# Adaptive-layernorm block with linear attention, gated GELU residual and block-quantized feed-forward

A Trainium2 kernel in raw Bass, and a series of changes to it. Each change is traced through the code, then its result is given.

The kernel walks NCH = NB * CB chunks of TT = 4 token tiles. The tensor engine computes K, V and Q products for chunk j and transposes for chunk j + 1 while, one batch behind, it runs attention output, `transpose_x` and the feed-forward product for chunk i = j - CB; a closing loop handles the last batch, which has no new chunk beside it. The scalar engine applies exp, log and GELU and writes the high parts of split operands, the vector engine writes the low parts, sums, norms and quantization, gpsimd does gates, rstd, dequantization and final adds, and the sync engine moves data. PSUM holds `qkv_ps`, `ta_ps`, `tx_ps` and `o_ps`; in the last batch `OUT_BANKS` reuses `qkv_ps` and `ta_ps[0]` for attention output. Every cross-engine order is a counted semaphore, and those in `from_start` are counted from an offset of `START`.

## The inputs

The reference program's inputs, by name, type and shape:

~~~text
L0_attn_x: float32 [4, 2048, 512]
L0_attn_Wq: float32 [512, 512]
L0_attn_bq: float32 [512]
L0_attn_Wk: float32 [512, 512]
L0_attn_bk: float32 [512]
L0_attn_Wv: float32 [512, 512]
L0_attn_bv: float32 [512]
L0_attn_Wo: float32 [512, 512]
L0_attn_bo: float32 [512]
L0_ffn_weight: float32 [512, 512]
L0_ffn_bias: float32 [512]
L0_c: float32 [4, 512]
L0_wmod: float32 [512, 3072]
~~~

## The kernel

This version passes the check below. Parts that the changes do not touch are left out, as marked.

~~~python
from contextlib import ExitStack
import concourse.bass as bass
from concourse import mybir
def adaln_block(nc, x, wq, wk, wv, wo, wffn, wmod, c_t, bq_t, bk_t, bv_t, bo, bffn, out):
    f32 = mybir.dt.float32
    f32r = mybir.dt.float32r
    fp8 = mybir.dt.float8e4
    ALU = mybir.AluOpType
    ACT = mybir.ActivationFunctionType
    AX = mybir.AxisListType.X
    P = 128
    NB, S, D = x.shape
    KB = D // P
    TT = 4
    CT = TT * P
    CB = S // CT
    NCH = NB * CB
    BLK = 32
    NBLK = D // BLK
    LN_EPS = 1e-5
    ATT_EPS = 1e-6
    AMAX_TO_S64 = 64.0 / 7.5
    S64_MIN = 64.0 * 1e-30
    X_CAP = 2.0 ** 60
    LN_EXP_SET = "natural_log_exp_and_others"
    GELU_SET = "gelu_apprx_tanh_and_others"
    K_, V_, Q_ = range(3)
# ... lines 28 to 35 left out
    rows_dram = nc.dram_tensor("mod_rows", (NB, 5, D), f32, kind="Internal").ap()
    ctx = ExitStack()
    with ctx:
        def sb(name, shape, dt=f32):
            return ctx.enter_context(nc.sbuf_tensor(name, shape, dt))
        def sem(name):
            return ctx.enter_context(nc.semaphore(name))
# ... lines 43 to 80 left out
        vea = sb("vea", [P, TT])
        rsa = sb("rsa", [P, TT])
        mhalf = sb("mhalf", [P, TT])
        k_acc = sb("k_acc", [P, KB, CB])
        kv_acc = sb("kv_acc", [P, KB, CB])
        ks = sb("ks", [P, KB])
        kse = sb("kse", [P, KB])
        kmx = sb("kmx", [P, KB])
        rk = sb("rk", [P, KB])
        kv = sb("kv", [P, KB])
        na = sb("na", [P, KB])
        st6b = sb("st6b", [P, TT, 6])
        mvb = sb("mvb", [P, TT, 2])
        veb = sb("veb", [P, TT])
        rsb = sb("rsb", [P, TT])
        amax = sb("amax", [P, TT, NBLK])
        s64 = sb("s64", [P, TT, NBLK])
        r64 = sb("r64", [P, TT, NBLK])
        qkv_ps = [ctx.enter_context(nc.psum_tensor(f"qkv_ps{i}", [P, CT], f32)) for i in range(3)]
        ta_ps = [ctx.enter_context(nc.psum_tensor(f"ta_ps{i}", [P, CT], f32)) for i in range(2)]
        tx_ps = ctx.enter_context(nc.psum_tensor("tx_ps", [P, CT], f32))
        o_ps = [ctx.enter_context(nc.psum_tensor(f"o_ps{i}", [P, D], f32)) for i in range(2)]
        WD_BANKS = [tx_ps, *o_ps, tx_ps]
        OUT_BANKS = [*qkv_ps, ta_ps[0]]
        SAW_BANKS = [*o_ps, tx_ps]
        SAW_ROOM = (h2[:, 0], h2[:, 1], ysc)
        MOD_ROWS = (GA, GB, SB, CB1)
        MOD_ROOM = ((2, q_ring[:, 1]), (5, q_ring[:, 2]), (3, ltb), (4, q_ring[:, 1]))
        c_ld, braw_ld, xa_ld, wo_ld, rows_ld = map(sem, ("c_ld", "braw_ld", "xa_ld", "wo_ld", "rows_ld"))
# ... lines 110 to 126 left out
        t_done = sem("t_done")
        hhi_ok, hlo_ok = sem("hhi_ok"), sem("hlo_ok")
        mm_done = sem("mm_done")
        ek_e, eq_e = sem("ek_e"), sem("eq_e")
        k_ok, v_ok, q_ok = sem("k_ok"), sem("v_ok"), sem("q_ok")
        kv_s = sem("kv_s")
        x_ok, ln_ok, r0_ok, t_ok, u_ok, uhi_ok = map(
            sem, ("x_ok", "ln_ok", "r0_ok", "t_ok", "u_ok", "uhi_ok"))
        gelu_ok, gg_ok = sem("gelu_ok"), sem("gg_ok")
        stb_ok = sem("stb_ok")
        rsb_ok = sem("rsb_ok")
        qn = sem("qn")
        xd_ok, x2b_ok, xhi_ok = map(sem, ("xd_ok", "x2b_ok", "xhi_ok"))
        START = 1
        r1_ok, ulo_ok, o_done, x2_ok, xt_done, xlo_ok, f_done, y_ok, fin_ok = from_start = [
            sem(s) for s in ("r1_ok", "ulo_ok", "o_done", "x2_ok", "xt_done", "xlo_ok", "f_done", "y_ok", "fin_ok")]
        block = ctx.enter_context(nc.Block())
        slot = lambda j: j & 1
        flat = "p k t -> p (k t)"
        passed = {e: sem(f"passed_{name}") for name, e in
                  (("sp", nc.sync), ("pool", nc.gpsimd), ("dve", nc.vector), ("act", nc.scalar))}
        def wait_apart(eng, s, value):
            eng.wait_ge(s, value)
            eng.sem_inc(passed[eng], 1)
        @block.sync
        def _(sp):
            def load_xa(j):
                wait_apart(sp, t_done, KB * (j + 1))
                sp.dma_start(xa[:, :, :], x_v[(j + 1) & (NCH - 1)]).then_inc(xa_ld, 16)
            def load_xb(i, t):
                sp.wait_ge(x2_ok, START + (TT * i + t - 1 if t >= 2 else TT * i))
                sp.dma_start(xb[:, t % 2, :], x_v[i][:, t, :]).then_inc(xb_ld[t % 2], 16)
            def store(i, t, gs):
                sp.wait_ge(fin_ok, START + TT * i + t + 1)
                sp.dma_start(out_v[i][:, t, :], xg[:, gs, t, :]).then_inc(out_st[t], 16)
            def load_rows(n):
                sp.wait_ge(fin_ok, START + TT * CB * n)
                sp.dma_start(rows[:, :, :], rows_dram[bass.ds(n, 1), :, :].rearrange("a r d -> a (r d)").to_broadcast([P, 5 * D])
                             ).then_inc(rows_ld, 16)
            sp.dma_start(ct[:, :, :], c_t).then_inc(c_ld, 16)
            sp.dma_start(xa[:, :, :], x_v[0]).then_inc(xa_ld, 16)
            sp.dma_start(q_ring[:, 3, :, :], wmod_v[1]).then_inc(wmod_ld[1], 16)
            sp.dma_start(q_ring[:, 0, :, :], w_v[0]).then_inc(w_ld[0], 16)
            sp.dma_start(g[:, :, :], wmod_v[0]).then_inc(wmod_ld[0], 16)
            for i in (1, 2):
                sp.dma_start(q_ring[:, i, :, :], w_v[i]).then_inc(w_ld[i], 16)
            for i, b in enumerate((bk_t, bv_t, bq_t)):
                sp.dma_start(b_raw[:, i, :], b).then_inc(braw_ld, 16)
            sp.dma_start(xb[0:64, 1, :], bo.to_broadcast([64, D])).then_inc(bo_ld, 16)
            sp.dma_start(xb[0:NB, 0, :], bffn.to_broadcast([NB, D])).then_inc(bf_ld, 16)
            def load_wmod(m):
                grp, room = MOD_ROOM[m]
                sp.dma_start(room[:, :, :], wmod_v[grp]).then_inc(wmod_ld[grp], 16)
            load_wmod(2)
            sp.wait_ge(casa_ok, 2)
            sp.dma_start(g[:, :, :], wffn_v).then_inc(wffn_ld, 16)
            load_xa(0)
            sp.dma_start(q_ring[:, 3, :, :], wo_v).then_inc(wo_ld, 16)
            for m in range(2):
                sp.wait_ge(w_lo_ok, m + 2)
                load_wmod(m)
            sp.wait_ge(row_ok, 1)
            load_wmod(3)
            sp.wait_ge(rows_fin, 1)
            sp.dma_start(rows_dram, rows[0:NB, :, :]).then_inc(rows_st, 16)
            with nc.sync.Fori(1, CB) as j:
                load_xa(j)
            sp.wait_ge(rows_st, 16)
            with nc.sync.Fori(1, NB) as n:
                load_rows(n - 1)
# ... lines 197 to 220 left out
            for t in range(TT):
                sp.wait_ge(out_st[t], 16 * (START + NCH))
        @block.tensor
        def _(pe):
            def product(psum, parts, start=True, stop=True):
                for m, (a, b) in enumerate(parts):
                    last = pe.matmul(psum, a, b, start=start and m == 0, stop=stop and m == len(parts) - 1)
                return last
            def split3(a_hi, a_lo, b_hi, b_lo):
                return [(a_hi, b_hi), (a_lo, b_hi), (a_hi, b_lo)]
            def transpose_a(j, kb):
                if kb == 0:
                    pe.wait_ge(xn_ok, TT * (j + 1))
                if not (isinstance(j, int) and j == 0 and kb < 2):
                    pe.wait_ge(hlo_ok, KB * j + kb - 1)
                for t in range(TT):
                    last = pe.transpose(ta_ps[kb % 2][:, t * P:(t + 1) * P], xa[:, t, kb * P:(kb + 1) * P], ident[:, :])
                last.then_inc(t_done, 1)
            def qkv(j, fb, which, hs=0):
                if not (isinstance(j, int) and j == 0 and fb == 0):
                    pe.wait_ge((k_ok, v_ok, q_ok)[which], KB * j + fb)
                f = slice(fb * P, (fb + 1) * P)
                for kb in range(KB):
                    if fb == 0 and which == K_:
                        pe.wait_ge(hhi_ok, KB * j + kb + 1)
                        pe.wait_ge(hlo_ok, KB * j + kb + 1)
                    last = product(qkv_ps[which][:, :], split3(w_hi[:, which, kb, f], w_lo[:, which, kb, f],
                                                               hu_hi[:, hs, kb, :], hu_lo[:, hs, kb, :]),
                                   start=kb == 0, stop=kb == KB - 1)
                last.then_inc(mm_done, 1)
            def attn_out(i, t, banks):
                if t == 0:
                    pe.wait_ge(uhi_ok, KB * (i + 1))
                    pe.wait_ge(ulo_ok, START + KB * (i + 1))
                k = slice(t * P, (t + 1) * P)
                product(banks[t][:, :],
                        [p for kb in range(KB) for p in split3(u_hi[:, kb, k], u_lo[:, kb, k],
                                                               wo_hi[:, kb, :], wo_lo[:, kb, :])]
                        + [(sel[:, :], bo_rows[:, :])]).then_inc(o_done, 1)
            def transpose_x(i, t):
                pe.wait_ge(xd_ok, TT * i + t + 1)
                pe.wait_ge(xlo_ok, START + TT * i + t)
                for kb in range(KB):
                    last = pe.transpose(tx_ps[:, kb * P:(kb + 1) * P], h2[:, t % 2, kb * P:(kb + 1) * P], ident[:, :])
                last.then_inc(xt_done, 1)
            def ffn(i, t):
                pe.wait_ge(xhi_ok, TT * i + t + 1)
                pe.wait_ge(xlo_ok, START + TT * i + t + 1)
                product(o_ps[t % 2][:, :],
                        [p for kb in range(KB) for p in split3(xd_hi[:, t % 2, kb, :], xd_lo[:, t % 2, kb, :],
                                                               wd_hi[:, kb, :], wd_lo[:, kb, :])]).then_inc(f_done, 1)
            def mod_row(psum, wm):
                for kb in range(KB):
                    last = pe.matmul(psum[0:NB, :], st[:, kb, :], wm[:, kb, :], start=kb == 0, stop=kb == KB - 1)
                return last
            def row_to_columns(m):
                for ob in range(KB):
                    col = (m * KB + ob) * NB
                    last = pe.transpose(tx_ps[:, col:col + NB], h2[0:NB, m, ob * P:(ob + 1) * P], ident[0:NB, 0:NB])
                last.then_inc(col_ok, 1)
            def late_row(m):
                grp, room = MOD_ROOM[m]
                pe.wait_ge(wmod_ld[grp], 16)
                if m >= 2:
                    pe.wait_ge(row_cp, m - 1)
                mod_row(o_ps[m % 2], room).then_inc(row_ok, 1)
            pe.wait_ge(silu_v, 3)
            pe.wait_ge(wmod_ld[1], 16)
            mod_row(o_ps[0], q_ring[:, 3]).then_inc(casa_ok, 1)
            pe.wait_ge(ident_ok, 2)
            transpose_a(0, 0)
# ... lines 292 to 294 left out
            pe.wait_ge(wmod_ld[0], 16)
            mod_row(o_ps[1], g).then_inc(casa_ok, 1)
            transpose_a(0, 2)
            transpose_a(0, 3)
            for fb in range(KB):
# ... lines 300 to 321 left out
                        for ob in range(KB):
                            col = (which * KB + ob) * 2 * NB
                            last = pe.transpose(ta_ps[0][:, col:col + 2 * NB],
                                                SAW_ROOM[which][0:2 * NB, ob * P:(ob + 1) * P],
                                                ident[0:2 * NB, 0:2 * NB])
                    last.then_inc(bias_ok, 1)
                late_row(fb)
                if fb == KB - 2:
                    pe.wait_ge(bias_cp, 6)
                    transpose_a(1, 0)
                    transpose_a(1, 1)
            pe.wait_ge(wd_q, 5 * TT)
            pe.wait_ge(row_cp, KB)
            for kb in range(KB):
                if kb == 3:
                    pe.wait_ge(wd_lo_ok, 1)
                for t in range(TT):
                    last = pe.transpose(WD_BANKS[kb][:, t * P:(t + 1) * P], g[:, t, kb * P:(kb + 1) * P], ident[:, :])
                last.then_inc(wd_t, 1)
            with nc.tensor.Fori(1, CB) as j:
                for fb in range(KB):
                    for which in (K_, V_, Q_):
                        if fb == KB - 1 and which == Q_:
                            transpose_a(j + 1, 2)
                            transpose_a(j + 1, 3)
                        qkv(j, fb, which, slot(j))
                    if fb == KB - 2:
                        transpose_a(j + 1, 0)
                        transpose_a(j + 1, 1)
            pe.wait_ge(wd_lo_ok, KB)
            pe.wait_ge(wo_hi_ok, 1)
            pe.wait_ge(wo_lo_ok, 1)
            pe.wait_ge(bo_lo_ok, 1)
            pe.wait_ge(sel_ok, 3)
            with nc.tensor.Fori(1, NB) as n:
                with nc.tensor.Fori(0, CB) as c:
                    j = n * CB + c
                    i = j - CB
                    def attn(t):
                        if t < 2:
                            pe.wait_ge(y_ok, START + (TT * i + t - 1 if t else TT * i))
                        else:
                            pe.wait_ge(gelu_ok, TT * i + t - 1)
                        attn_out(i, t, o_ps * 2)
                    def ffn_(t):
                        if t < 2:
                            pe.wait_ge(gelu_ok, TT * i + t + 3)
                        else:
                            pe.wait_ge(y_ok, START + TT * i + t - 1)
                        ffn(i, t)
                    for fb in range(2):
                        for which in (K_, V_, Q_):
                            qkv(j, fb, which)
                    for t in range(TT):
                        attn(t)
                    qkv(j, 2, K_)
                    qkv(j, 2, V_)
                    transpose_x(i, 0)
                    qkv(j, 2, Q_)
                    ffn_(0)
                    transpose_x(i, 1)
                    qkv(j, 3, K_)
                    ffn_(1)
                    transpose_x(i, 2)
                    qkv(j, 3, V_)
                    transpose_x(i, 3)
                    transpose_a(j + 1, 0)
                    transpose_a(j + 1, 1)
                    qkv(j, 3, Q_)
                    ffn_(2)
                    transpose_a(j + 1, 2)
                    transpose_a(j + 1, 3)
                    ffn_(3)
            pe.wait_ge(k_ok, KB * NCH)
            pe.wait_ge(v_ok, KB * NCH)
            pe.wait_ge(q_ok, KB * NCH)
            pe.wait_ge(hlo_ok, KB * (NCH + 1))
            def out(i, t):
                if not (isinstance(i, int) and i == NCH - CB):
                    pe.wait_ge(gelu_ok, TT * (i - 1) + t + 1)
                attn_out(i, t, OUT_BANKS)
            def back(i, t):
                pe.wait_ge(y_ok, START + (TT * i + t - 1))
                ffn(i, t)
            for t in range(TT):
                out(NCH - CB, t)
            transpose_x(NCH - CB, 0)
            with nc.tensor.Fori(NCH - CB, NCH - 1) as i:
                back(i, 0)
                transpose_x(i, 1)
                back(i, 1)
                transpose_x(i, 2)
                back(i, 2)
                out(i + 1, 0)
                transpose_x(i, 3)
                out(i + 1, 1)
                back(i, 3)
                out(i + 1, 2)
                out(i + 1, 3)
                transpose_x(i + 1, 0)
            back(NCH - 1, 0)
            for t in range(1, TT):
                transpose_x(NCH - 1, t)
                back(NCH - 1, t)
        @block.scalar
        def _(act):
            def h_high(j, kb, hs=0, free=None):
                act.wait_ge(t_done, KB * j + kb + 1)
                if kb == 0:
                    if free is not None:
                        act.wait_ge(mm_done, free)
                    act.wait_ge(ca_ok, j + 1)
                nc.scalar.activation(hu_hi[:, hs, kb, :], ta_ps[kb % 2][:, :], ACT.Identity,
                                     scale=ca_cur[:, kb:kb + 1]).then_inc(hhi_ok, 1)
            def exp_of(j, fb, which):
                e, bias, used, done = ((ek, BK, v_ok, ek_e) if which == K_ else (eq, BQ, q_ok, eq_e))
                act.wait_ge(mm_done, 3 * (KB * j + fb) + (1 if which == K_ else 3))
                if isinstance(j, int) and j == 0 and fb == 0:
                    act.wait_ge(bcur_ok, 1)
                else:
                    act.wait_ge(used, KB * j + fb)
                nc.scalar.activation(e[:, :], qkv_ps[which][:, :], ACT.Exp,
                                     bias=b_cur[:, bias, fb:fb + 1]).then_inc(done, 1)
                act.wait_ge(done, 3 * (KB * j + fb) + 1)
                nc.scalar.activation(e[:, :], e[:, :], ACT.Relu, bias=1.0, scale=-1.0).then_inc(done, 1)
                act.wait_ge(done, 3 * (KB * j + fb) + 2)
                nc.scalar.activation(e[:, :], e[:, :], ACT.Identity, bias=1.0, scale=-1.0).then_inc(done, 1)
            def log_x(i, c, fb):
                act.wait_ge(x_ok, KB * i + fb + 1)
                act.wait_ge(r1_ok, START + (KB * i + fb - 1 if fb else KB * i))
                nc.scalar.activation(lt[:, fb % 2, :], q_ring[:, c, fb, :], ACT.Ln, bias=1.0).then_inc(ln_ok, 1)
            def first_recip(i, fb):
                act.wait_ge(ln_ok, KB * i + fb + 1)
                nc.scalar.activation(lt[:, fb % 2, :], lt[:, fb % 2, :], ACT.Exp, scale=-1.0).then_inc(r0_ok, 1)
            def u_high(i, fb, n, u=None):
                u = tb[:, fb % 2, :] if u is None else u
                if fb == 0:
                    act.wait_ge(o_done, START + TT * i)
                    act.wait_ge(kv_s, 6 * (n + 1))
                wait_apart(act, u_ok, KB * i + fb + 1)
                nc.scalar.activation(u_hi[:, fb, :], u, ACT.Identity,
                                     scale=na[:, fb:fb + 1]).then_inc(uhi_ok, 1)
            def gelu(i, t, gs, bank, stored):
                act.wait_ge(o_done, START + TT * i + t + 1)
                act.wait_ge(out_st[t], 16 * (START + stored))
                nc.scalar.activation(xg[:, gs, t, :], bank[:, :], ACT.Gelu_apprx_tanh).then_inc(gelu_ok, 1)
            def xd_high(i, t):
                act.wait_ge(xt_done, START + TT * i + t + 1)
                act.wait_ge(f_done, START + (TT * i + t - 1 if t else TT * i))
                nc.scalar.activation(xd_hi[:, t % 2, :, :].rearrange(flat), tx_ps[:, :],
                                     ACT.Identity).then_inc(xhi_ok, 1)
            def a_only(j):
                first = isinstance(j, int)
                for fb in range(KB):
                    exp_of(j, fb, K_)
                    if fb == KB - 1:
                        h_high(j + 1, 2, slot(j + 1))
                        h_high(j + 1, 3, slot(j + 1))
                    exp_of(j, fb, Q_)
                    if fb == KB - 2:
                        h_high(j + 1, 0, slot(j + 1), None if first else 3 * KB * j)
                        h_high(j + 1, 1, slot(j + 1))
            nc.scalar.preload_act_table_set(LN_EXP_SET)
            act.wait_ge(c_ld, 16)
            nc.scalar.activation(sg[:, 0, :, :], ct[:, :, :], ACT.Exp, scale=-1.0).then_inc(silu_e, 1)
            def w_high(i):
                act.wait_ge(w_ld[i], 16)
                nc.scalar.activation(w_hi[:, i, :, :], q_ring[:, i, :, :], ACT.Identity).then_inc(w_hi_ok, 1)
            w_high(0)
# ... lines 491 to 493 left out
            w_high(2)
            act.wait_ge(bo_ld, 16)
            nc.scalar.activation(bo_rows[:, :], xb[0:64, 1, :], ACT.Identity).then_inc(bo_hi_ok, 1)
            a_only(0)
            for kb in range(KB):
                act.wait_ge(wd_t, kb + 1)
                nc.scalar.activation(wd_hi[:, kb, :], WD_BANKS[kb][:, :], ACT.Identity).then_inc(wd_hi_ok, 1)
            act.wait_ge(wo_ld, 16)
            nc.scalar.activation(wo_hi[:, :, :], q_ring[:, 3, :, :], ACT.Identity).then_inc(wo_hi_ok, 1)
            with nc.scalar.Fori(1, CB) as j:
                a_only(j)
            with nc.scalar.Fori(1, NB) as n:
                act.wait_ge(bcur_ok, n + 1)
                with nc.scalar.Fori(0, CB) as c:
                    j = n * CB + c
# ... lines 509 to 540 left out
                    h_high(j + 1, 3)
            def gelu_(i, t):
                gelu(i, t, slot(i), OUT_BANKS[t], i - 1)
            def u_high_(i, c, fb):
                u_high(i, fb, NB - 1, q_ring[:, c, fb, :])
# ... lines 546 to 554 left out
            first_recip(i, 3)
            u_high_(i, 0, 1)
            u_high_(i, 0, 2)
            u_high_(i, 0, 3)
            nc.scalar.preload_act_table_set(GELU_SET)
            act.wait_ge(t_done, KB * (NCH + 1))
            for t in range(TT):
                gelu_(i, t)
            nc.scalar.preload_act_table_set(LN_EXP_SET)
            with nc.scalar.Fori(0, CB - 1) as c:
                i = c + (NCH - CB)
                log_x(i + 1, c + 1, 0)
                log_x(i + 1, c + 1, 1)
                first_recip(i + 1, 0)
                first_recip(i + 1, 1)
                xd_high(i, 0)
                log_x(i + 1, c + 1, 2)
                first_recip(i + 1, 2)
                xd_high(i, 1)
                u_high_(i + 1, c + 1, 0)
                log_x(i + 1, c + 1, 3)
                first_recip(i + 1, 3)
# ... lines 577 to 579 left out
                u_high_(i + 1, c + 1, 3)
                nc.scalar.preload_act_table_set(GELU_SET)
                gelu_(i + 1, 0)
                xd_high(i, 3)
                gelu_(i + 1, 1)
                gelu_(i + 1, 2)
                gelu_(i + 1, 3)
                nc.scalar.preload_act_table_set(LN_EXP_SET)
            for t in range(TT):
                xd_high(NCH - 1, t)
        @block.gpsimd
        def _(pool):
            def rstd_a(j):
                wait_apart(pool, sta_ok, 5 * (j + 1))
                nc.gpsimd.tensor_scalar(vea[:, :], mva[:, :, 1], LN_EPS, None, ALU.add).then_inc(rsa_ok, 1)
                pool.wait_ge(rsa_ok, 2 * j + 1)
                nc.gpsimd.tensor_tensor(rsa[:, :], vea[:, :], mhalf[:, :], ALU.pow).then_inc(rsa_ok, 1)
            def u_of(i, c, fb, u=None):
                u = tb[:, fb % 2, :] if u is None else u
                wait_apart(pool, r1_ok, START + KB * i + fb + 1)
                nc.gpsimd.tensor_tensor(u, q_ring[:, c, fb, :], tb[:, fb % 2, :],
                                        ALU.mult).then_inc(u_ok, 1)
            def gate(i, t, n, gs):
                if t == 0:
                    pool.wait_ge(rows_ld, 16 * (n + 1))
                wait_apart(pool, gelu_ok, TT * i + t + 1)
                nc.gpsimd.tensor_tensor(xg[:, gs, t, :], xg[:, gs, t, :], rows[:, GA, :], ALU.mult).then_inc(gg_ok, 1)
            def rstd_b(i, t):
                s = TT * i + t
                wait_apart(pool, stb_ok, 2 * s + 2)
                nc.gpsimd.tensor_scalar(veb[:, t:t + 1], mvb[:, t, 1:2], LN_EPS, None, ALU.add).then_inc(rsb_ok, 1)
                pool.wait_ge(rsb_ok, 2 * s + 1)
                nc.gpsimd.tensor_tensor(rsb[:, t:t + 1], veb[:, t:t + 1], mhalf[:, 0:1], ALU.pow).then_inc(rsb_ok, 1)
            def dequant(i, t):
                s = TT * i + t
                wait_apart(pool, qn, 6 * s + 6)
                nc.gpsimd.tensor_tensor(h2[:, t % 2, :].rearrange("p (b e) -> p b e", e=BLK),
                                        y8[:, t % 2, :].rearrange("p (b e) -> p b e", e=BLK),
                                        s64[:, t, :].unsqueeze(2).to_broadcast([P, NBLK, BLK]),
                                        ALU.mult).then_inc(xd_ok, 1)
            def add_bias(i, t, gs):
                wait_apart(pool, qn, 6 * (TT * i + t) + 6)
                nc.gpsimd.tensor_tensor(xg[:, gs, t, :], xg[:, gs, t, :], rows[:, GBB, :], ALU.add).then_inc(x2b_ok, 1)
            def final(i, t, gs):
                s = TT * i + t
                pool.wait_ge(y_ok, START + s + 1)
                wait_apart(pool, x2b_ok, s + 1)
                nc.gpsimd.tensor_tensor(xg[:, gs, t, :], xg[:, gs, t, :], ysc[:, :], ALU.add).then_inc(fin_ok, 1)
# ... lines 628 to 668 left out
            def u_of_(i, c, fb):
                u_of(i, c, fb, q_ring[:, c, fb, :])
            def gate_(i, t):
                gate(i, t, NB - 1, slot(i))
            i = NCH - CB
            for fb in range(KB):
                u_of_(i, 0, fb)
            gate_(i, 0)
            gate_(i, 1)
            rstd_b(i, 0)
            gate_(i, 2)
            rstd_b(i, 1)
            gate_(i, 3)
            dequant(i, 0)
            with nc.gpsimd.Fori(0, CB - 1) as c:
                i = c + (NCH - CB)
                gs = slot(i)
                add_bias(i, 0, gs)
                dequant(i, 1)
                rstd_b(i, 2)
# ... lines 689 to 699 left out
                final(i, 2, gs)
                gate_(i + 1, 0)
                add_bias(i, 3, gs)
                rstd_b(i + 1, 0)
                gate_(i + 1, 1)
                rstd_b(i + 1, 1)
                final(i, 3, gs)
                dequant(i + 1, 0)
                gate_(i + 1, 2)
                gate_(i + 1, 3)
            i, gs = NCH - 1, slot(NCH - 1)
            add_bias(i, 0, gs)
            dequant(i, 1)
            rstd_b(i, 2)
# ... lines 714 to 724 left out
        def _(dve):
            def stats_a(j):
                dve.wait_ge(xa_ld, 16 * (j + 1))
                for t in range(TT):
                    last = nc.vector.bn_stats(st6a[:, t, :], xa[:, t, :])
                last.then_inc(sta_ok, 1)
                wait_apart(dve, sta_ok, 5 * j + 1)
                for t in range(TT):
                    nc.vector.bn_aggr(mva[:, t, :], st6a[:, t, :]).then_inc(sta_ok, 1)
            def norm_a(j):
                dve.wait_ge(rsa_ok, 2 * (j + 1))
                dve.wait_ge(sta_ok, 5 * (j + 1))
                for t in range(TT):
                    nc.vector.tensor_scalar(xa[:, t, :], xa[:, t, :], mva[:, t, 0:1], rsa[:, t:t + 1],
                                            ALU.subtract, ALU.mult).then_inc(xn_ok, 1)
            def ca_now(j):
                if not (isinstance(j, int) and j == 0):
                    dve.wait_ge(hlo_ok, KB * j)
                nc.vector.tensor_copy(ca_cur[:, :], ca1[:, j & (NCH - 1), :]).then_inc(ca_ok, 1)
            def h_low(j, kb, hs=0):
                dve.wait_ge(hhi_ok, KB * j + kb + 1)
                nc.vector.scalar_tensor_tensor(out=hu_lo[:, hs, kb, :], in0=ta_ps[kb % 2][:, :], scalar=ca_cur[:, kb:kb + 1],
                                               in1=hu_hi[:, hs, kb, :].bitcast(f32), op0=ALU.mult,
                                               op1=ALU.subtract).then_inc(hlo_ok, 1)
            def k_of(j, fb, c):
                dve.wait_ge(ek_e, 3 * (KB * j + fb) + 3)
                nc.vector.scalar_tensor_tensor(out=ek[:, :], in0=qkv_ps[K_][:, :], scalar=b_cur[:, BK1, fb:fb + 1],
                                               in1=ek[:, :], op0=ALU.add, op1=ALU.max,
                                               accum_out=k_acc[:, fb, bass.ds(c, 1)]).then_inc(k_ok, 1)
            def v_of(j, fb, c):
                dve.wait_ge(mm_done, 3 * (KB * j + fb) + 2)
                dve.wait_ge(k_ok, KB * j + fb + 1)
                nc.vector.scalar_tensor_tensor(out=ek[:, :], in0=qkv_ps[V_][:, :], scalar=b_cur[:, BV, fb:fb + 1],
                                               in1=ek[:, :], op0=ALU.add, op1=ALU.mult,
                                               accum_out=kv_acc[:, fb, bass.ds(c, 1)]).then_inc(v_ok, 1)
            def q_of(j, fb, c, i=None):
                dve.wait_ge(eq_e, 3 * (KB * j + fb) + 3)
                if i is not None:
                    dve.wait_ge(u_ok, KB * i + fb + 1)
                nc.vector.scalar_tensor_tensor(out=q_ring[:, c, fb, :], in0=qkv_ps[Q_][:, :],
                                               scalar=b_cur[:, BQ1, fb:fb + 1], in1=eq[:, :],
                                               op0=ALU.add, op1=ALU.max).then_inc(q_ok, 1)
            def batch_sums(n):
# ... lines 768 to 772 left out
                dve.wait_ge(kv_s, b + 2)
                nc.vector.tensor_scalar(kse[:, :], ks[:, :], 1.0 / ATT_EPS, None, ALU.mult).then_inc(kv_s, 1)
                nc.vector.tensor_scalar(kmx[:, :], ks[:, :], 1e-37, None, ALU.max).then_inc(kv_s, 1)
                dve.wait_ge(kv_s, b + 4)
                nc.vector.reciprocal(rk[:, :], kmx[:, :]).then_inc(kv_s, 1)
# ... lines 778 to 780 left out
            def x_of(i, c, fb):
                dve.wait_ge(q_ok, KB * i + fb + 1)
                nc.vector.tensor_scalar(q_ring[:, c, fb, :], q_ring[:, c, fb, :], kse[:, fb:fb + 1], X_CAP,
                                        ALU.mult, ALU.min).then_inc(x_ok, 1)
            def newton_a(i, c, fb, freed):
                dve.wait_ge(r0_ok, KB * i + fb + 1)
                dve.wait_ge(*freed)
                nc.vector.scalar_tensor_tensor(out=tb[:, fb % 2, :], in0=q_ring[:, c, fb, :], scalar=1.0,
                                               in1=lt[:, fb % 2, :], op0=ALU.add, op1=ALU.mult).then_inc(t_ok, 1)
            def newton_b(i, fb):
                dve.wait_ge(t_ok, KB * i + fb + 1)
                nc.vector.scalar_tensor_tensor(out=tb[:, fb % 2, :], in0=tb[:, fb % 2, :], scalar=2.0,
                                               in1=lt[:, fb % 2, :], op0=ALU.subtract, op1=ALU.mult).then_inc(r1_ok, 1)
            def newton(i, c, fb):
                s = KB * i + fb
                newton_a(i, c, fb, (ulo_ok, START + (s - 1 if fb else s)))
                newton_b(i, fb)
            def u_low(i, fb, u=None):
                u = tb[:, fb % 2, :] if u is None else u
                dve.wait_ge(uhi_ok, KB * i + fb + 1)
                nc.vector.scalar_tensor_tensor(out=u_lo[:, fb, :], in0=u, scalar=na[:, fb:fb + 1],
                                               in1=u_hi[:, fb, :].bitcast(f32), op0=ALU.mult,
                                               op1=ALU.subtract).then_inc(ulo_ok, 1)
            def x2_add(i, t, gs=1):
                dve.wait_ge(gg_ok, TT * i + t + 1)
                dve.wait_ge(xb_ld[t % 2], 32 * i + 16 * (t // 2 + 1))
                nc.vector.tensor_tensor(xg[:, gs, t, :], xg[:, gs, t, :], xb[:, t % 2, :], ALU.add).then_inc(x2_ok, 1)
            def x2_stats(i, t, gs=1):
                wait_apart(dve, x2_ok, START + TT * i + t + 1)
                nc.vector.bn_stats(st6b[:, t, :], xg[:, gs, t, :]).then_inc(stb_ok, 1)
            def x2_aggr(i, t):
                wait_apart(dve, stb_ok, 2 * (TT * i + t) + 1)
                nc.vector.bn_aggr(mvb[:, t, :], st6b[:, t, :]).then_inc(stb_ok, 1)
            def h_blocks(t):
                return h2[:, t % 2, :].rearrange("p (b e) -> p b e", e=BLK)
            def q_centre(i, t, gs=1):
                s = TT * i + t
                dve.wait_ge(stb_ok, 2 * s + 2)
                dve.wait_ge(xt_done, START + (s - 1 if t else s))
                nc.vector.scalar_tensor_tensor(out=h2[:, t % 2, :], in0=xg[:, gs, t, :], scalar=mvb[:, t, 0:1],
                                               in1=rows[:, CB1, :], op0=ALU.subtract, op1=ALU.mult).then_inc(qn, 1)
            def q_adaln(i, t):
                s = TT * i + t
                dve.wait_ge(rsb_ok, 2 * s + 2)
                dve.wait_ge(qn, 6 * s + 1)
                nc.vector.scalar_tensor_tensor(out=h2[:, t % 2, :], in0=h2[:, t % 2, :], scalar=rsb[:, t:t + 1],
                                               in1=rows[:, SB, :], op0=ALU.mult, op1=ALU.add).then_inc(qn, 1)
            def q_amax(i, t):
                dve.wait_ge(qn, 6 * (TT * i + t) + 2)
                nc.vector.tensor_reduce(amax[:, t, :], h_blocks(t), AX, ALU.max,
                                        apply_absolute_value=True).then_inc(qn, 1)
            def q_scale(i, t):
                dve.wait_ge(qn, 6 * (TT * i + t) + 3)
                nc.vector.tensor_scalar(s64[:, t, :], amax[:, t, :], AMAX_TO_S64, S64_MIN, ALU.mult,
                                        ALU.max).then_inc(qn, 1)
            def q_recip(i, t):
                dve.wait_ge(qn, 6 * (TT * i + t) + 4)
                nc.vector.reciprocal(r64[:, t, :], s64[:, t, :]).then_inc(qn, 1)
            def q_grid(i, t):
                wait_apart(dve, qn, 6 * (TT * i + t) + 5)
                nc.vector.tensor_tensor(y8[:, t % 2, :].rearrange("p (b e) -> p b e", e=BLK), h_blocks(t),
                                        r64[:, t, :].unsqueeze(2).to_broadcast([P, NBLK, BLK]), ALU.mult,
                                        saturate=False).then_inc(qn, 1)
            def xd_low(i, t):
                dve.wait_ge(xhi_ok, TT * i + t + 1)
                nc.vector.tensor_tensor(xd_lo[:, t % 2, :, :].rearrange(flat), tx_ps[:, :],
                                        xd_hi[:, t % 2, :, :].rearrange(flat).bitcast(f32),
                                        ALU.subtract).then_inc(xlo_ok, 1)
            def y_of(i, t):
                dve.wait_ge(f_done, START + TT * i + t + 1)
                dve.wait_ge(fin_ok, START + TT * i + t)
                nc.vector.tensor_tensor(ysc[:, :], o_ps[t % 2][:, :], rows[:, GB, :], ALU.mult).then_inc(y_ok, 1)
            def biases(n):
                if not (isinstance(n, int) and n == 0):
                    dve.wait_ge(q_ok, KB * CB * n)
                nc.vector.tensor_copy(b_cur[:, :, :], b_all[:, n, :, :]).then_inc(bcur_ok, 1)
                dve.wait_ge(bcur_ok, n + 1)
# ... lines 858 to 869 left out
            def w_low(i):
                dve.wait_ge(w_hi_ok, i + 1)
                nc.vector.tensor_tensor(w_lo[:, i, :, :], q_ring[:, i, :, :], w_hi[:, i, :, :].bitcast(f32),
                                        ALU.subtract).then_inc(w_lo_ok, 1)
# ... lines 874 to 930 left out
            def row_in(m):
                r = MOD_ROWS[m]
                dve.wait_ge(row_ok, m + 1)
                nc.vector.tensor_scalar(rows[0:NB, r, :], o_ps[m % 2][0:NB, :], 1.0 if r == CB1 else 0.0, None,
                                        ALU.add).then_inc(row_cp, 1)
# ... lines 936 to 945 left out
            def a_only(j, c, between=lambda fb: None):
                for fb in range(KB):
                    k_of(j, fb, c)
                    v_of(j, fb, c)
                    if fb == KB - 1:
                        h_low(j + 1, 2, slot(j + 1))
                        h_low(j + 1, 3, slot(j + 1))
                    q_of(j, fb, c)
                    if fb == 0:
                        stats_a(j + 1)
                        ca_now(j + 1)
                    if fb == 1:
                        norm_a(j + 1)
                    if fb == KB - 2:
                        h_low(j + 1, 0, slot(j + 1))
                        h_low(j + 1, 1, slot(j + 1))
                    between(fb)
# ... lines 963 to 1068 left out
            def newton_(m, c, fb):
                newton_a(m, c, fb, (u_ok, KB * m + (fb - 1 if fb else 0)))
                newton_b(m, fb)
            def u_low_(m, c, fb):
                u_low(m, fb, q_ring[:, c, fb, :])
            def first_tiles(m, behind):
                gs = slot(m)
                x2_add(m, 0, gs)
                x2_stats(m, 0, gs)
                x2_aggr(m, 0)
                behind(0)
                q_centre(m, 0, gs)
                x2_add(m, 1, gs)
                q_adaln(m, 0)
                x2_stats(m, 1, gs)
                q_amax(m, 0)
                x2_aggr(m, 1)
                q_scale(m, 0)
                q_recip(m, 0)
                behind(1)
                q_grid(m, 0)
# ... lines 1090 to 1104 left out
            with nc.vector.Fori(0, CB - 1) as c:
# ... lines 1106 to 1116 left out
                x_of(m, cm, 2)
                q_scale(i, 1)
                x_of(m, cm, 3)
                q_recip(i, 1)
                newton_(m, cm, 0)
                q_grid(i, 1)
                y_of(i, 0)
                q_centre(i, 2, gs)
                x2_add(i, 3, gs)
                newton_(m, cm, 1)
                q_adaln(i, 2)
                x2_stats(i, 3, gs)
                q_amax(i, 2)
                xd_low(i, 1)
                q_scale(i, 2)
                x2_aggr(i, 3)
                q_recip(i, 2)
                newton_(m, cm, 2)
                q_grid(i, 2)
                u_low_(m, cm, 0)
                newton_(m, cm, 3)
                y_of(i, 1)
                u_low_(m, cm, 1)
                q_centre(i, 3, gs)
                u_low_(m, cm, 2)
                xd_low(i, 2)
                q_adaln(i, 3)
                u_low_(m, cm, 3)
                q_amax(i, 3)
                y_of(i, 2)
                q_scale(i, 3)
                q_recip(i, 3)
                q_grid(i, 3)
                first_tiles(m, lambda step: xd_low(i, 3) if step == 0 else y_of(i, 3))
            i, gs = NCH - 1, slot(NCH - 1)
            xd_low(i, 0)
            x2_add(i, 2, gs)
            q_centre(i, 1, gs)
            x2_stats(i, 2, gs)
            q_adaln(i, 1)
# ... lines 1157 to 1183 left out
def kernel(L0_attn_x, L0_attn_Wq, L0_attn_bq, L0_attn_Wk, L0_attn_bk, L0_attn_Wv, L0_attn_bv, L0_attn_Wo,
# ... lines 1185 to 1188 left out
    def columns(v):
        return np.ascontiguousarray(np.moveaxis(np.asarray(v).reshape(*v.shape[:-1], 4, 128), -1, 0).swapaxes(1, -1))
# ... lines 1191 to 1199 left out
    args = [nc.dram_tensor(k, v.shape, f32, kind="ExternalInput").ap() for k, v in arrays.items()]
    out = nc.dram_tensor("out", arrays["x"].shape, f32, kind="ExternalOutput").ap()
# ... lines 1202 to 1205 left out
~~~

## The check

Each version is built for the chip and then run in the instruction-level simulator with its race detector on. The run must end, and the outputs must be finite and agree with the reference within bounds. A version can fail by a data race (a PSUM bank conflict among them), a semaphore race, a deadlock, NaN or inf, wrong values, a read of memory that it has not written, or a refusal by the build. The simulator fills memory that was never written with NaN and refuses most reads of bytes that still belong to an earlier tile.

## Change 1, to the kernel above

~~~diff
--- before.py
+++ after.py
@@ -403,9 +403,10 @@
             def back(i, t):
                 pe.wait_ge(y_ok, START + (TT * i + t - 1))
                 ffn(i, t)
-            for t in range(TT):
+            for t in range(TT - 1):
                 out(NCH - CB, t)
             transpose_x(NCH - CB, 0)
+            out(NCH - CB, TT - 1)
             with nc.tensor.Fori(NCH - CB, NCH - 1) as i:
                 back(i, 0)
                 transpose_x(i, 1)
@@ -417,8 +418,8 @@
                 out(i + 1, 1)
                 back(i, 3)
                 out(i + 1, 2)
+                transpose_x(i + 1, 0)
                 out(i + 1, 3)
-                transpose_x(i + 1, 0)
             back(NCH - 1, 0)
             for t in range(1, TT):
                 transpose_x(NCH - 1, t)
@@ -558,8 +559,10 @@
             u_high_(i, 0, 3)
             nc.scalar.preload_act_table_set(GELU_SET)
             act.wait_ge(t_done, KB * (NCH + 1))
-            for t in range(TT):
+            for t in range(TT - 1):
                 gelu_(i, t)
+            xd_high(i, 0)
+            gelu_(i, 3)
             nc.scalar.preload_act_table_set(LN_EXP_SET)
             with nc.scalar.Fori(0, CB - 1) as c:
                 i = c + (NCH - CB)
@@ -567,7 +570,6 @@
                 log_x(i + 1, c + 1, 1)
                 first_recip(i + 1, 0)
                 first_recip(i + 1, 1)
-                xd_high(i, 0)
                 log_x(i + 1, c + 1, 2)
                 first_recip(i + 1, 2)
                 xd_high(i, 1)
@@ -583,9 +585,10 @@
                 xd_high(i, 3)
                 gelu_(i + 1, 1)
                 gelu_(i + 1, 2)
+                xd_high(i + 1, 0)
                 gelu_(i + 1, 3)
                 nc.scalar.preload_act_table_set(LN_EXP_SET)
-            for t in range(TT):
+            for t in range(1, TT):
                 xd_high(NCH - 1, t)
         @block.gpsimd
         def _(pool):
@@ -703,8 +706,8 @@
                 rstd_b(i + 1, 0)
                 gate_(i + 1, 1)
                 rstd_b(i + 1, 1)
+                dequant(i + 1, 0)
                 final(i, 3, gs)
-                dequant(i + 1, 0)
                 gate_(i + 1, 2)
                 gate_(i + 1, 3)
             i, gs = NCH - 1, slot(NCH - 1)
@@ -1120,12 +1123,12 @@
                 q_recip(i, 1)
                 newton_(m, cm, 0)
                 q_grid(i, 1)
-                y_of(i, 0)
+                x2_add(i, 3, gs)
                 q_centre(i, 2, gs)
-                x2_add(i, 3, gs)
                 newton_(m, cm, 1)
                 q_adaln(i, 2)
                 x2_stats(i, 3, gs)
+                y_of(i, 0)
                 q_amax(i, 2)
                 xd_low(i, 1)
                 q_scale(i, 2)
@@ -1135,19 +1138,20 @@
                 q_grid(i, 2)
                 u_low_(m, cm, 0)
                 newton_(m, cm, 3)
-                y_of(i, 1)
                 u_low_(m, cm, 1)
                 q_centre(i, 3, gs)
                 u_low_(m, cm, 2)
                 xd_low(i, 2)
                 q_adaln(i, 3)
+                y_of(i, 1)
+                q_amax(i, 3)
                 u_low_(m, cm, 3)
-                q_amax(i, 3)
-                y_of(i, 2)
                 q_scale(i, 3)
                 q_recip(i, 3)
                 q_grid(i, 3)
-                first_tiles(m, lambda step: xd_low(i, 3) if step == 0 else y_of(i, 3))
+                y_of(i, 2)
+                xd_low(i, 3)
+                first_tiles(m, lambda step: None if step == 0 else y_of(i, 3))
             i, gs = NCH - 1, slot(NCH - 1)
             xd_low(i, 0)
             x2_add(i, 2, gs)
~~~

The change issues `transpose_x` and `xd_high` of tile 0 ahead of `out` and `gelu_` of tile 3, and reorders gpsimd and vector work in the last-batch loop. Two things are to be checked: whether `dequant` of tile 0 can raise `xd_ok` before `out` of tile 3, at the start and in the loop, and whether the later `y_of` calls leave every `final` able to proceed.

Before the loop, with i = NCH - CB, gpsimd's order is `gate_(i, 2)`, `rstd_b(i, 1)`, `gate_(i, 3)`, `dequant(i, 0)`; the diff moves `dequant` only inside the loop. `gate_(i, 3)` waits for `gelu_ok` at `TT * i + 4`. The scalar engine now issues `gelu_` for tiles 0 to 2, then `xd_high(i, 0)`, then `gelu_(i, 3)`, so `gelu_ok` stands at `TT * i + 3` when it reaches `xd_high`.

`xd_high(i, 0)` waits for `xt_done` at `START + TT * i + 1`, which `transpose_x(i, 0)` raises. That transpose waits for `xd_ok` at `TT * i + 1`, which `dequant(i, 0)` raises, behind `gate_(i, 3)`. The gate waits for `gelu_(i, 3)`, behind `xd_high(i, 0)`. The circle is closed: scalar, tensor, gpsimd, scalar. Inside the loop `dequant(i + 1, 0)` stands ahead of `gate_(i + 1, 2)` and `gate_(i + 1, 3)`, so this circle exists only at the start.

The moved `y_of(i, 0)` waits for `f_done` from `back(i, 0)`, which follows the blocked `transpose_x`. No `final` of this batch is put to the test, because the tensor engine never enters the loop.

Verdict: it deadlocks.

Result: the version deadlocked.

~~~text
DeadlockException: Deadlock detected!
simulate(): machine quiescent with 6 timeline(s) still parked — deadlock:
  Core 0: ACT waits for PE, PE waits for PL, PL waits for ACT.
  The program has branches, so an instruction said to be still to come may never run.
  Core 0: ACT is stuck at I-2129 (EventSemaphore, just before kernel.py:472): xt_done (Sem185) is 49 and must be >= 50. PE I-1319 (Matmult, kernel.py:264) would add 1, but comes 4 instructions after I-1315, where PE is stuck; 7 more instructions would add to it.
  Core 0: PE is stuck at I-1315 (EventSemaphore, just before kernel.py:264): xd_ok (Sem178) is 48 and must be >= 49. PL I-2582 (TensorTensor, kernel.py:619) would add 1, but comes 3 instructions after I-2578, where PL is stuck; 7 more instructions would add to it.
[cut]
~~~

## Change 2, to the kernel above

~~~diff
--- before.py
+++ after.py
@@ -375,19 +375,19 @@
                     for t in range(TT):
                         attn(t)
                     qkv(j, 2, K_)
+                    transpose_x(i, 0)
                     qkv(j, 2, V_)
-                    transpose_x(i, 0)
                     qkv(j, 2, Q_)
+                    transpose_x(i, 1)
                     ffn_(0)
-                    transpose_x(i, 1)
                     qkv(j, 3, K_)
                     ffn_(1)
                     transpose_x(i, 2)
                     qkv(j, 3, V_)
-                    transpose_x(i, 3)
+                    qkv(j, 3, Q_)
                     transpose_a(j + 1, 0)
                     transpose_a(j + 1, 1)
-                    qkv(j, 3, Q_)
+                    transpose_x(i, 3)
                     ffn_(2)
                     transpose_a(j + 1, 2)
                     transpose_a(j + 1, 3)
@@ -403,11 +403,13 @@
             def back(i, t):
                 pe.wait_ge(y_ok, START + (TT * i + t - 1))
                 ffn(i, t)
-            for t in range(TT):
-                out(NCH - CB, t)
+            out(NCH - CB, 0)
+            out(NCH - CB, 1)
             transpose_x(NCH - CB, 0)
             with nc.tensor.Fori(NCH - CB, NCH - 1) as i:
+                out(i, 2)
                 back(i, 0)
+                out(i, 3)
                 transpose_x(i, 1)
                 back(i, 1)
                 transpose_x(i, 2)
~~~

The change reorders `transpose_x` among `qkv`, `ffn_` and `transpose_a` in the main loop, and moves two of the first last-batch `out` calls into the following loop. Two things are to be checked: whether `dequant(NCH - CB, 0)` can raise `xd_ok` with only `out` of tiles 0 and 1 issued, and whether `out` runs exactly once per tile, so that `o_done` counts tiles.

With i = NCH - CB, the tensor engine issues `out` for tiles 0 and 1, then `transpose_x(i, 0)`, and only inside the loop `out(i, 2)`. At that point `o_done` can reach `START + TT * i + 2`. `transpose_x(i, 0)` waits for `xd_ok` at `TT * i + 1`, raised by `dequant(i, 0)`. On gpsimd that stands behind `gate_(i, 2)` and `gate_(i, 3)`.

`gate_(i, 2)` waits for `gelu_ok` at `TT * i + 3`, so for `gelu_(i, 2)`. That waits for `o_done` at `START + TT * i + 3`, the increment of `out(i, 2)`, which follows the blocked `transpose_x(i, 0)` on the tensor queue. Tensor waits for gpsimd, gpsimd for scalar, scalar for tensor, and nothing can advance.

There is a second fault. The loop body still issues `out(i + 1, 2)` and `out(i + 1, 3)`, and the next trip's new lines issue `out` for the same chunk and tiles again. Each repeat raises `o_done` twice more, so it would stop counting tiles. It needs a second trip, while the circle above holds the engine before the first.

Verdict: it deadlocks.

Result: the version deadlocked.

~~~text
DeadlockException: Deadlock detected!
simulate(): machine quiescent with 6 timeline(s) still parked — deadlock:
  Core 0: PE waits for PL, PL waits for ACT, ACT waits for PE.
  The program has branches, so an instruction said to be still to come may never run.
  Core 0: PE is stuck at I-1302 (EventSemaphore, just before kernel.py:264): xd_ok (Sem178) is 48 and must be >= 49. PL I-2592 (TensorTensor, kernel.py:618) would add 1, but comes 8 instructions after I-2580, where PL is stuck; 7 more instructions would add to it.
  Core 0: PL is stuck at I-2580 (EventSemaphore, just before kernel.py:608): gelu_ok (Sem173) is 50 and must be >= 51. ACT I-2137 (Activation, kernel.py:469) would add 1, but comes 1 instruction after I-2136, where ACT is stuck; 5 more instructions would add to it.
[cut]
~~~

## Change 3, to the kernel above

This one passes the check and is taken as given; later changes start from it.

~~~diff
--- before.py
+++ after.py
@@ -558,8 +558,10 @@
             u_high_(i, 0, 3)
             nc.scalar.preload_act_table_set(GELU_SET)
             act.wait_ge(t_done, KB * (NCH + 1))
-            for t in range(TT):
+            for t in range(TT - 1):
                 gelu_(i, t)
+            xd_high(i, 0)
+            gelu_(i, 3)
             nc.scalar.preload_act_table_set(LN_EXP_SET)
             with nc.scalar.Fori(0, CB - 1) as c:
                 i = c + (NCH - CB)
@@ -567,7 +569,6 @@
                 log_x(i + 1, c + 1, 1)
                 first_recip(i + 1, 0)
                 first_recip(i + 1, 1)
-                xd_high(i, 0)
                 log_x(i + 1, c + 1, 2)
                 first_recip(i + 1, 2)
                 xd_high(i, 1)
@@ -583,9 +584,10 @@
                 xd_high(i, 3)
                 gelu_(i + 1, 1)
                 gelu_(i + 1, 2)
+                xd_high(i + 1, 0)
                 gelu_(i + 1, 3)
                 nc.scalar.preload_act_table_set(LN_EXP_SET)
-            for t in range(TT):
+            for t in range(1, TT):
                 xd_high(NCH - 1, t)
         @block.gpsimd
         def _(pool):
@@ -678,8 +680,8 @@
             rstd_b(i, 0)
             gate_(i, 2)
             rstd_b(i, 1)
+            dequant(i, 0)
             gate_(i, 3)
-            dequant(i, 0)
             with nc.gpsimd.Fori(0, CB - 1) as c:
                 i = c + (NCH - CB)
                 gs = slot(i)
@@ -703,8 +705,8 @@
                 rstd_b(i + 1, 0)
                 gate_(i + 1, 1)
                 rstd_b(i + 1, 1)
+                dequant(i + 1, 0)
                 final(i, 3, gs)
-                dequant(i + 1, 0)
                 gate_(i + 1, 2)
                 gate_(i + 1, 3)
             i, gs = NCH - 1, slot(NCH - 1)
@@ -1120,12 +1122,12 @@
                 q_recip(i, 1)
                 newton_(m, cm, 0)
                 q_grid(i, 1)
-                y_of(i, 0)
+                x2_add(i, 3, gs)
                 q_centre(i, 2, gs)
-                x2_add(i, 3, gs)
                 newton_(m, cm, 1)
                 q_adaln(i, 2)
                 x2_stats(i, 3, gs)
+                y_of(i, 0)
                 q_amax(i, 2)
                 xd_low(i, 1)
                 q_scale(i, 2)
@@ -1135,19 +1137,20 @@
                 q_grid(i, 2)
                 u_low_(m, cm, 0)
                 newton_(m, cm, 3)
-                y_of(i, 1)
                 u_low_(m, cm, 1)
                 q_centre(i, 3, gs)
                 u_low_(m, cm, 2)
                 xd_low(i, 2)
                 q_adaln(i, 3)
+                y_of(i, 1)
+                q_amax(i, 3)
                 u_low_(m, cm, 3)
-                q_amax(i, 3)
-                y_of(i, 2)
                 q_scale(i, 3)
                 q_recip(i, 3)
                 q_grid(i, 3)
-                first_tiles(m, lambda step: xd_low(i, 3) if step == 0 else y_of(i, 3))
+                y_of(i, 2)
+                xd_low(i, 3)
+                first_tiles(m, lambda step: None if step == 0 else y_of(i, 3))
             i, gs = NCH - 1, slot(NCH - 1)
             xd_low(i, 0)
             x2_add(i, 2, gs)
~~~

## Change 4, on top of change 3

~~~diff
--- before.py
+++ after.py
@@ -403,9 +403,10 @@
             def back(i, t):
                 pe.wait_ge(y_ok, START + (TT * i + t - 1))
                 ffn(i, t)
-            for t in range(TT):
+            for t in range(TT - 1):
                 out(NCH - CB, t)
             transpose_x(NCH - CB, 0)
+            out(NCH - CB, TT - 1)
             with nc.tensor.Fori(NCH - CB, NCH - 1) as i:
                 back(i, 0)
                 transpose_x(i, 1)
@@ -417,8 +418,8 @@
                 out(i + 1, 1)
                 back(i, 3)
                 out(i + 1, 2)
+                transpose_x(i + 1, 0)
                 out(i + 1, 3)
-                transpose_x(i + 1, 0)
             back(NCH - 1, 0)
             for t in range(1, TT):
                 transpose_x(NCH - 1, t)
~~~

The change issues `transpose_x` of tile 0 ahead of `out` of tile 3 on the tensor engine, both before the last-batch loop and inside it. Two things are to be checked: whether `dequant` of tile 0 can raise `xd_ok` without anything that follows `out` of tile 3, and whether `xlo_ok` shows `tx_ps` fully read before the earlier `transpose_x(i + 1, 0)` writes it.

In the version it starts from, gpsimd's order at the start is `gate_(i, 2)`, `rstd_b(i, 1)`, `dequant(i, 0)`, `gate_(i, 3)`. The highest `gelu_ok` wait ahead of `dequant` is `TT * i + 3`, raised by `gelu_(i, 2)` from the third `out`. In `first_tiles`, `q_grid(m, 0)` follows `x2_add` of tiles 0 and 1 only. In the loop `dequant(i + 1, 0)` precedes `gate_(i + 1, 2)`, and `y_of(i, 3)`, ahead of `q_grid(m, 0)`, needs `back(i, 3)`, which the tensor engine issues before the moved transpose. Gpsimd has `dequant` of tile 0 before `gate_` of tile 3, so the tile-3 `out` feeds nothing that the transpose needs.

`transpose_x(i + 1, 0)` waits for `xlo_ok` at `START + TT * (i + 1)`, the count after `xd_low(i, 3)`. That instruction reads `tx_ps` and itself waits for `xhi_ok` from `xd_high(i, 3)`, the bank's other reader, so both reads are over. That instruction, `xd_low(i, 3)`, stands before `first_tiles` and does not need `out(i + 1, 3)`. That `out` writes `ta_ps[0]`, a different tensor.

Verdict: it passes the check.

Result: the version passed the check.
